# A change to a kernel

A Trainium2 kernel in raw Bass. Each change is traced through the code before it is run; then its result is given, and at the end why.

## The inputs

From the reference program:

~~~python
kernel_name = 'mk_vit_tower_d1_tok_img1024_r4_ce68cd'
~~~

The reference program's inputs, by name, type and shape:

~~~text
x: float32 [16, 256, 64, 2]
L0_tok_log_dt: float32 [256]
L0_tok_inv_A_real: float32 [256, 64]
L0_tok_A_imag: float32 [256, 64]
L0_tok_B_ri: float32 [256, 64, 2]
L0_attn_norm1_g: float32 [256]
L0_attn_norm1_b: float32 [256]
L0_attn_qkv_w: float32 [768, 256]
L0_attn_proj_w: float32 [256, 256]
L0_attn_proj_b: float32 [256]
L0_attn_norm2_g: float32 [256]
L0_attn_norm2_b: float32 [256]
L0_attn_fc1_w: float32 [1024, 256]
L0_attn_fc1_b: float32 [1024]
L0_attn_fc2_w: float32 [256, 1024]
L0_attn_fc2_b: float32 [256]
L0_ffn_Wq: float32 [256, 256]
L0_ffn_routers: float32 [255, 256]
L0_ffn_leaf_keys: float32 [256, 256]
L0_ffn_leaf_values: float32 [256, 256]
L0_ffn_Wout_w: float32 [256, 256]
L0_ffn_Wout_b: float32 [256]
~~~

## The kernel

This version passes the check below. Parts that the changes do not touch are left out, as marked.

~~~python
from contextlib import ExitStack
import concourse.bass as bass
from concourse import mybir
ALU = mybir.AluOpType
ACT = mybir.ActivationFunctionType
F32 = mybir.dt.float32
F32R = mybir.dt.float32r
P = 128
B, H, N, L = 16, 256, 64, 256
D = L
KD = D // P
HALVES = H // P
EPS = 1e-5
EPS_ATTN = 1e-6
NE = 8
NA = 8
# ... lines 17 to 23 stand in the diff
HEADS, HD = 16, 16
HPB = P // HD
QW = P + HPB
HID = 1024
JH = HID // P
TT = 4
GT = TT * P
GROUPS = B * H // GT
ORDER = (0, 2, 1, 3)
LAST = GROUPS - 1
# ... lines 34 to 47 stand in the diff
    with ExitStack() as ctx:
        def size(shape):
            n = 4
            for s in shape[1:]:
                n *= s
            return -(-n // 32) * 32
        cursor = [-(-nc.sbuf_base // 32) * 32]
        def sb(name, shape, dt=F32):
            t = nc.alloc_sbuf_tensor_at(name, shape, dt, offset=cursor[0])
            cursor[0] += size(shape)
            return t
# ... lines 59 to 62 left out
        def sem(name):
            s = ctx.enter_context(nc.semaphore(name))
            return s
        def lsem(name):
            s = sem(name)
            sems.append(s)
            return s
        h0 = sb("h0", [P, HALVES, B, D])
        mr = sb("mr", [P, 2, HALVES, B])
        kvm = sb("kvm", [P, B, KD, QW])
        const = sb("const", [P, P + P + HPB])
        ident, mask, mask8 = const[:, 0:P], const[:, P:2 * P], const[:, 2 * P:2 * P + HPB]
        ones = sb("ones", [P, P])
        halfpow = sb("halfpow", [P, 2, TT])
# ... lines 77 to 93 stand in the diff
        projh, projl = (sb(f"proj{x}", [P, KD, D], F32R) for x in "hl")
        fc1h, fc1l = (sb(f"fc1{x}", [P, KD, HID], F32R) for x in "hl")
        fc2h, fc2l = (sb(f"fc2{x}", [P, JH, D], F32R) for x in "hl")
        gateh, gatel = (sb(f"gate{x}", [P, KD, LEAVES], F32R) for x in "hl")
# ... lines 98 to 110 stand in the diff
        wqraw = sb("wqraw", [P, KD, D])
# ... lines 112 to 119 stand in the diff
        tokev = sb("tokev", [P, 2, CH // 2, SH])
        qkvh, qkvl = (sb(f"qkv{x}", [P, KD, 3 * D], F32R) for x in "hl")
        xh = sb("xh", [P, TT, D])
        bst1 = sb("bst1", [P, TT, 6])
        mv1 = sb("mv1", [P, TT, 2])
        pst1 = sb("pst1", [P, 4, TT])
        tables_at = cursor[0]
        yh, yl = (sb(f"y{x}", [P, 2, KD, GT], F32R) for x in "hl")
        qraw_at = cursor[0]
        qe = sb("qe", [P, KD, GT])
        qr = sb("qr", [P, KD, GT])
        qraw_end = cursor[0]
        ke = sb("ke", [P, 2, D])
        kr = sb("kr", [P, 2, D])
        kt = sb("kt", [P, 2, D])
        vt = sb("vt", [P, 2, KD, P + 1])
        phase1_end = cursor[0]
# ... lines 137 to 148 stand in the diff
        x1 = sb("x1", [P, TT, D])
        att = sb("att", [P, TT, D])
        zden = sb("zden", [P, TT * KD, HPB])
        zrec = sb("zrec", [P, TT * KD, HPB])
# ... lines 153 to 156 left out
        assert cursor[0] <= rest_at
# ... lines 158 to 166 left out
        th = sb("th", [P, TT, LEAVES])
        lpA = sb("lpA", [P, TT, LEAVES // 2])
        lpB = sb("lpB", [P, TT, LEAVES])
# ... lines 170 to 176 left out
        pst4 = sb("pst4", [P, 4, TT])
        assert max(cursor[0], phase1_end) <= nc.sbuf_usable_end, (cursor[0], phase1_end)
        PS = ps("PS", [P, 8, 512])
        def bank(b, w=512):
# ... lines 181 to 193 stand in the diff
        tokout = lsem("tokout")
        h0st = [lsem(f"h0st{i}") for i in range(2)]
        h0ld = [sem(f"h0ld{g}") for g in range(GROUPS)]
        ld_bias = sem("ld_bias")
        st1, r1done, xh1 = lsem("st1"), lsem("r1done"), lsem("xh1")
        yT, yaff, yhd, yld = lsem("yT"), lsem("yaff"), lsem("yhd"), lsem("yld")
        qmm, qact, qdone = lsem("qmm"), lsem("qact"), lsem("qdone")
        qst = [lsem(f"qst{i}") for i in range(KD)]
        kvmm, kvact, kdone = lsem("kvmm"), lsem("kvact"), lsem("kdone")
        ksmm, kvdone = lsem("ksmm"), lsem("kvdone")
        qfd = lsem("qfd")
        attmm, attdone, attT, attTh, attTl = (lsem(x) for x in ("attmm", "attdone", "attT", "attTh", "attTl"))
        x1done, x1b = lsem("x1done"), lsem("x1b")
        prmm, x2done, v2done, xh2done = (lsem(x) for x in ("prmm", "x2done", "v2done", "xh2done"))
        x2T, x2Thd, x2Tld, r2done = (lsem(x) for x in ("x2T", "x2Thd", "x2Tld", "r2done"))
        f1mm, gact, gldone, f2mm = (lsem(x) for x in ("f1mm", "gact", "gldone", "f2mm"))
        h1done, v4done, x4done, o1done = (lsem(x) for x in ("h1done", "v4done", "x4done", "o1done"))
        x4T, x4Thd, x4Tld, gtmm = (lsem(x) for x in ("x4T", "x4Thd", "x4Tld", "gtmm"))
# ... lines 212 to 217 stand in the diff
            pe.matmul(dst, ah, bh, start=start, stop=False, **kw)
            pe.matmul(dst, al, bh, start=False, stop=False, **kw)
# ... lines 220 to 232 stand in the diff
            sp.dma_start(fc1bias[:, :], fc1_b).then_inc(ld_const, 16)
            sp.dma_start(qkvraw[:, :, :], qkvT.rearrange("(k p) o -> p k o", p=P)).then_inc(ld_qkv, 16)
            for s in sems:
                sp.sem_inc(s, CREDIT)
            def load_c(it, par):
                n = 2 * it + par
                sp.wait_ge(c0done, CREDIT + n - 1)
                sp.wait_ge(wdone, CREDIT + 2 * (n - 1))
                sp.dma_start(craw[:, par, 0, :, :], c_ri[:, :, bass.ds(n * CH, CH), :].rearrange(
                    "r n h c -> (r n) h c")).then_inc(cld[par], 16)
# ... lines 243 to 277 stand in the diff
                sp.dma_start(dst[:, :], src.unsqueeze(0).to_broadcast([P, D])).then_inc(ld_bias, 16)
            def load_q(g):
                sp.wait_ge(attmm, CREDIT + g)
                for k in range(KD):
                    sp.dma_start(qf[:, k, :, :].rearrange("p t x -> p (t x)"),
                                 qs[k, :, bass.ds(g, 1), :].rearrange("p o x -> p (o x)")).then_inc(qfd, 16)
            def store_out(g):
                sp.wait_ge(outdone, CREDIT + 2 * (g + 1))
                for half in range(HALVES):
                    sp.dma_start(out[bass.ds(2 * g, 2), half * P:(half + 1) * P, :].rearrange("c p d -> p c d"),
                                 outb[:, 2 * half:2 * half + 2, :]).then_inc(outst, 16)
            for g in range(2):
                for k in range(KD):
                    sp.wait_ge(qst[k], CREDIT + 16 * (g + 1))
                load_q(g)
            for k in range(KD):
                sp.wait_ge(qst[k], CREDIT + 16 * GROUPS)
            load_q(2)
            with sp.Fori(2, GROUPS - 1) as g:
                load_q(g + 1)
                store_out(g - 2)
            store_out(GROUPS - 3)
            store_out(GROUPS - 2)
            store_out(GROUPS - 1)
            sp.wait_ge(outst, CREDIT + 32 * GROUPS)
        @block.gpsimd
        def _(pool):
            count = [0]
            def link(ins):
# ... lines 307 to 332 stand in the diff
                    apart(pool)
                    pool.tensor_tensor(w[:, par, :, :, 1:ND].rearrange("p h c d -> p d h c"), c, u,
                                       ALU.mult).then_inc(wdone, 1)
            def scales(u):
                pool.wait_ge(st1, CREDIT + 8 * (u + 1))
                pool.wait_ge(xh1, CREDIT + 6 * u)
                k = CREDIT + 3 * u
                v = mv1[:, :, 1]
                apart(pool)
                pool.tensor_scalar(pst1[:, 0, :], v, EPS, None, ALU.add).then_inc(r1done, 1)
# ... lines 343 to 349 stand in the diff
            for u in range(GROUPS):
                scales(u)
            pool.wait_ge(ld_bias, 16 * 3)
            def rows(bias):
                return bias[:, :].unsqueeze(1).to_broadcast([P, TT, D])
            def add_proj_bias(g):
                pool.wait_ge(x1done, CREDIT + 4 * (g + 1))
                pool.tensor_tensor(x1[:, :, :], x1[:, :, :], rows(pbias), ALU.add).then_inc(x1b, 1)
            def rstd(g, stats, per, mv, pst, used, uses, done):
                pool.wait_ge(stats, CREDIT + per * (g + 1))
                pool.wait_ge(used, CREDIT + uses * g)
                apart(pool)
                pool.tensor_scalar(pst[:, 0, :], mv[:, :, 1], EPS, None, ALU.add).then_inc(done, 1)
# ... lines 363 to 366 left out
            def residual(g):
# ... lines 368 to 373 left out
                pool.tensor_tensor(r_, h, x, ALU.add).then_inc(r2done, 1)
                pool.wait_ge(r2done, CREDIT + 2 * g + 1)
                apart(pool)
                pool.tensor_tensor(r, r, rows(fc2bias), ALU.add).then_inc(r2done, 1)
            def out_bias(g):
                pool.wait_ge(h1done, CREDIT + 11 * (g + 1))
                pool.wait_ge(outdone, CREDIT + 2 * g)
                pool.tensor_tensor(o1[:, :, :], h1[:, :, :], rows(woutbias), ALU.add).then_inc(o1done, 1)
# ... lines 382 to 392 left out
            for k in range(KD):
                pool.wait_ge(qst[k], CREDIT + 16 * GROUPS)
            turn(1, True, True)
            with pool.Fori(2, GROUPS) as it:
                turn(it, True, True)
# ... lines 398 to 431 stand in the diff
                for k in range(KD):
                    act.activation(bank(k), bank(k), ACT.Identity, bias=nrm[:, 1, k:k + 1],
                                   scale=nrm[:, 0, k:k + 1]).then_inc(yaff, 1)
                for k in range(KD):
                    act.wait_ge(yaff, CREDIT + KD * u + k + 1)
                    act.activation(yh[:, u % 2, k, :], bank(k), ACT.Copy).then_inc(yhd, 1)
            def q_parts(u, o):
                act.wait_ge(qmm, CREDIT + KD * u + o + 1)
                act.wait_ge(qst[o], CREDIT + 16 * u)
                act.activation(qe[:, o, :], bank(4 + o), ACT.Exp).then_inc(qact, 1)
                act.activation(qr[:, o, :], bank(4 + o), ACT.Relu).then_inc(qact, 1)
            def kv_parts(u, p):
# ... lines 444 to 447 left out
                act.wait_ge(ksmm, CREDIT + n - 1)
                act.activation(ke[:, p % 2, :], PS[:, b, 0:D], ACT.Exp).then_inc(kvact, 1)
                act.activation(kr[:, p % 2, :], PS[:, b, 0:D], ACT.Relu).then_inc(kvact, 1)
                act.activation(vt[:, p % 2, :, 0:P], PS[:, b, D:2 * D].rearrange("p (k c) -> p k c", k=KD),
# ... lines 452 to 464 stand in the diff
                token_out(it, 0)
                store_h0(it, 0)
                if more:
                    operands(it + 1, 0)
                    tables_out(it + 1, 0)
                token_out(it, 1)
                store_h0(it, 1)
            operands(0, 0)
            tables_out(0, 0)
            with act.Fori(0, PAIRS - 1) as it:
# ... lines 475 to 481 stand in the diff
                act.activation(gateh[:, k, :], PS[:, 4, k * LEAVES:(k + 1) * LEAVES], ACT.Copy).then_inc(act_set, 1)
            act.wait_ge(pe_set, 2)
            for k in range(KD):
                act.activation(leafh[:, k, :], PS[:, 5, k * D:(k + 1) * D], ACT.Copy, scale=2.0 ** -LEVELS).then_inc(
                    act_set, 1)
# ... lines 487 to 498 left out
            act.activation(fc2h[:, :, :], fc2raw[:, :, :], ACT.Copy).then_inc(act_set, 1)
            quarter(0, True)
            act.activation(fc1h[:, 0, :], fc1raw[:, 0, :], ACT.Copy, scale=nrm[:, 2, 0:1]).then_inc(act_set, 1)
            quarter(1, True)
            act.activation(fc1h[:, 1, :], fc1raw[:, 1, :], ACT.Copy, scale=nrm[:, 2, 1:2]).then_inc(act_set, 1)
            def high(dst, b, made, g, used, uses, done):
                act.wait_ge(made, CREDIT + g + 1)
                act.wait_ge(used, CREDIT + uses)
                for k in range(KD):
                    act.activation(dst(k), bank(b + k), ACT.Copy).then_inc(done, 1)
            def gelu(g, j):
                n = JH * g + j
                act.wait_ge(f1mm, CREDIT + n + 1)
                act.activation(bank(j % 2), bank(j % 2), ACT.Gelu, bias=fc1bias[:, j:j + 1]).then_inc(gact, 1)
                act.wait_ge(gact, CREDIT + 2 * n + 1)
                act.wait_ge(f2mm, CREDIT + n - 1)
                act.activation(gh[:, j % 2, :], bank(j % 2), ACT.Copy).then_inc(gact, 1)
            def remake_x1(g):
                act.wait_ge(x2done, CREDIT + 11 * g)
                for t in range(TT):
                    m, r = (mr[:, x, t // 2, bass.ds(2 * g + t % 2, 1)] for x in range(2))
                    h = h0[:, t // 2, bass.ds(2 * g + t % 2, 1), :].rearrange("p o d -> p (o d)")
                    act.activation(x1[:, t, :], h, ACT.Identity, bias=m, scale=r).then_inc(x1done, 1)
            def normalize(dst, x, pst, g, scale, used, uses, done):
                act.wait_ge(scale, CREDIT + 3 * (g + 1))
                act.wait_ge(used, CREDIT + uses)
                for t in range(TT):
                    act.activation(dst[:, t, :], x[:, t, :], ACT.Identity, bias=pst[:, 3, t:t + 1],
                                   scale=pst[:, 1, t:t + 1]).then_inc(done, 1)
            def turn(it, a, m, f):
# ... lines 529 to 545 left out
                if f:
                    act.wait_ge(gtmm, CREDIT + it - 1)
                    act.wait_ge(tree, CREDIT + 16 * (it - 2))
                    for b in range(2):
                        act.activation(th[:, 2 * b:2 * b + 2, :], bank(6 + b), ACT.Tanh, scale=0.5).then_inc(
# ... lines 551 to 572 left out
            act.wait_ge(dve_set, DVE_W2)
# ... lines 574 to 585 left out
            for k in range(KD):
                act.wait_ge(qst[k], CREDIT + 16 * GROUPS)
# ... lines 588 to 593 left out
        def _(dve):
            count = [0]
            def link(ins):
                count[0] += 1
                ins.then_inc(dve_set, 1)
                dve.wait_ge(dve_set, count[0])
            def tt(out_, a, b, op):
                link(dve.tensor_tensor(out_, a, b, op))
            link(dve.memset(sgn[0:N, 0:1], -1.0))
            link(dve.memset(sgn[N:P, 0:1], 1.0))
            link(dve.memset(sgn[0:N, 1:2], 2.0))
            link(dve.memset(sgn[N:P, 1:2], -2.0))
            link(dve.memset(ones[:, :], 1.0))
            link(dve.memset(halfpow[:, :, :], -0.5))
            link(dve.memset(Wb[:, :, :, :, 0], 0.0))
            dve.wait_ge(act_tab, 2)
# ... lines 610 to 643 stand in the diff
                tt(x_, x, wr, ALU.mult)
                tt(x_, x_, t, ALU.add)
                tt(t, x, wi, ALU.mult)
# ... lines 647 to 680 stand in the diff
                dve.wait_ge(h0ld[u], 2 * 16)
                dve.wait_ge(xh1, CREDIT + 6 * u)
                for t in range(TT):
                    dve.bn_stats(bst1[:, t, :], tile(u, t)).then_inc(st1, 1)
# ... lines 685 to 687 left out
            def norm1_apply(u):
# ... lines 689 to 691 left out
                for t in range(TT):
                    dve.tensor_scalar(xh[:, t, :], tile(u, t), mv1[:, t, 0:1], pst1[:, 3, t:t + 1],
                                      ALU.subtract, ALU.mult).then_inc(xh1, 1)
# ... lines 695 to 699 left out
            def y_low(u):
                dve.wait_ge(kvmm, CREDIT + TT * (u - 1))
                for k in range(KD):
                    dve.wait_ge(yhd, CREDIT + KD * u + k + 1)
                    dve.tensor_tensor(yl[:, u % 2, k, :], bank(k), yh[:, u % 2, k, :].bitcast(F32),
                                      ALU.subtract).then_inc(yld, 1)
            def q_elu(u, o):
                dve.wait_ge(qact, CREDIT + 2 * (KD * u + o + 1))
                dve.scalar_tensor_tensor(qe[:, o, :], qe[:, o, :], 1.0, qr[:, o, :], ALU.min,
                                         ALU.add).then_inc(qdone, 1)
            def k_elu(u, p):
# ... lines 711 to 713 left out
                dve.scalar_tensor_tensor(kt[:, p % 2, :], ke[:, p % 2, :], 1.0, kr[:, p % 2, :], ALU.min,
                                         ALU.add).then_inc(kdone, 1)
            def kv_mask(u, i):
                c = 2 * u + i
                dve.wait_ge(ksmm, CREDIT + 2 * (c + 1))
                new = PS[:, 6 if u >= EARLY else 6 + i, 0:KD * (P + 1)].rearrange("p (k x) -> p k x", k=KD)
                m = kvm[:, c, :, :]
                dve.tensor_tensor(m[:, :, 0:P], new[:, :, 0:P], mask.unsqueeze(1).to_broadcast([P, KD, P]),
# ... lines 722 to 738 stand in the diff
                tt(gatel[:, k, :], PS[:, 4, k * LEAVES:(k + 1) * LEAVES], gateh[:, k, :].bitcast(F32), ALU.subtract)
            dve.wait_ge(act_set, 6)
            for k in range(KD):
# ... lines 742 to 749 stand in the diff
            tt(projl[:, :, :], projraw[:, :, :], projh[:, :, :].bitcast(F32), ALU.subtract)
            def quarter(u):
                if u + 1 < GROUPS:
# ... lines 753 to 757 left out
                if u + 2 < GROUPS:
                    norm1_stats(u + 2)
                k_elu(u, 0)
                if u + 1 < GROUPS:
# ... lines 762 to 767 left out
            dve.wait_ge(act_set, 7)
# ... lines 769 to 771 left out
            for k in range(KD):
                dve.wait_ge(act_set, 8 + k)
# ... lines 774 to 778 left out
            def attention(g, banks=(4, 5, 6)):
# ... lines 780 to 782 left out
                for b in range(3):
                    n = min(3, TT * KD - 3 * b)
                    r = PS[:, banks[b], 0:n * QW].rearrange("p (r x) -> p r x", x=QW)
                    dve.tensor_scalar(zden[:, 3 * b:3 * b + n, :], r[:, :, P:QW], EPS_ATTN, None,
                                      ALU.add).then_inc(attdone, 1)
# ... lines 788 to 799 left out
            def low(dst, high, b, used, uses, hdone, g, done):
                dve.wait_ge(used, CREDIT + uses)
                for k in range(KD):
                    dve.wait_ge(hdone, CREDIT + KD * g + k + 1)
                    dve.tensor_tensor(dst(k), bank(b + k), high(k).bitcast(F32), ALU.subtract).then_inc(done, 1)
# ... lines 805 to 830 left out
            def leaf_probabilities(g, first, last):
# ... lines 832 to 839 left out
                for level in range(max(first, 1), last):
                    n = 2 ** level
                    src, dst = ((lpA, lpB), (lpB, lpA))[level % 2 == 0]
# ... lines 843 to 926 left out
            for k in range(KD):
                dve.wait_ge(qst[k], CREDIT + 16 * GROUPS)
            turn(1, True, True, False)
            with dve.Fori(2, GROUPS) as it:
                turn(it, True, True, True)
            turn(GROUPS, False, True, True)
            turn(GROUPS + 1, False, False, True)
        @block.tensor
        def _(pe):
            def tokens(it, par):
# ... lines 937 to 952 stand in the diff
                        mm = pe.transpose(PS[:, b + k, t * P:(t + 1) * P], src[:, t, k * P:(k + 1) * P], ident)
                mm.then_inc(done, 1)
            def y_transposes(u):
# ... lines 956 to 958 left out
            def q_products(u, o):
# ... lines 960 to 962 left out
                for k in range(KD):
                    w = slice(o * P, (o + 1) * P)
                    mm = three(pe, bank(4 + o), qkvh[:, k, w], qkvl[:, k, w], yh[:, u % 2, k, :], yl[:, u % 2, k, :],
                               k == 0, k == KD - 1)
                mm.then_inc(qmm, 1)
            def kv_products(u, p):
                b = 2 + p % 2
                x = slice(ORDER[p] * P, (ORDER[p] + 1) * P)
                pe.wait_ge(kvact, CREDIT + 3 * (TT * u + p - 1))
                for k in range(KD):
                    mm = three(pe, bank(b), yh[:, u % 2, k, x], yl[:, u % 2, k, x], qkvh[:, k, D:3 * D],
                               qkvl[:, k, D:3 * D], k == 0, k == KD - 1)
                mm.then_inc(kvmm, 1)
            def kv_sums(u, p):
# ... lines 977 to 979 left out
                pe.wait_ge(kvdone, CREDIT + (2 * (2 * u + p // 2) if u >= EARLY else 2 * (2 * (u - 1) + p // 2 + 1)))
                for k in range(KD):
                    mm = pe.matmul(PS[:, 6 if u >= EARLY else 6 + p // 2, k * (P + 1):(k + 1) * (P + 1)], kt[:, p % 2, k * P:(k + 1) * P],
# ... lines 983 to 993 stand in the diff
                                   routraw[:, k, :], start=k == 0, stop=k == KD - 1)
            mm.then_inc(pe_set, 1)
            for o in range(KD):
                for k in range(KD):
                    mm = pe.matmul(PS[:, 5, o * D:(o + 1) * D], leafraw[:, k, o * P:(o + 1) * P], woutraw[:, k, :],
                                   start=k == 0, stop=k == KD - 1)
# ... lines 1000 to 1009 stand in the diff
            def quarter(u):
                q_products(u, 0)
                if u > 0:
# ... lines 1013 to 1017 left out
                if u + 1 < GROUPS:
# ... lines 1019 to 1026 left out
            def attention(g, banks=(4, 5, 6)):
# ... lines 1028 to 1030 left out
                for t in range(TT):
                    for k in range(KD):
                        r = t * KD + k
                        kv = kvm[:, bass.ds(2 * g + t % 2, 1), k, :].rearrange("p o x -> p (o x)")
                        mm = pe.matmul(PS[:, banks[r // 3], (r % 3) * QW:(r % 3 + 1) * QW], qf[:, k, t, :], kv,
                                       start=True, stop=True)
                mm.then_inc(attmm, 1)
            def rows_out(b, ah, al, wh, wl, done):
                for t in range(TT):
                    x = slice(t * P, (t + 1) * P)
                    for k in range(KD):
                        mm = three(pe, PS[:, b + t // 2, (t % 2) * D:(t % 2 + 1) * D], ah[:, k, x], al[:, k, x],
                                   wh[:, k, :], wl[:, k, :], k == 0, k == KD - 1)
                mm.then_inc(done, 1)
            def fc1(g, j):
# ... lines 1046 to 1052 left out
                for k in range(KD):
                    xh_, xl_ = (x[:, buf, k, :].rearrange("p o t -> p (o t)") for x in (x2Th, x2Tl))
                    mm = three(pe, bank(j % 2), fc1h[:, k, w], fc1l[:, k, w], xh_, xl_, k == 0, k == KD - 1)
                mm.then_inc(f1mm, 1)
            def fc2(g, j):
# ... lines 1058 to 1062 left out
                for t in range(TT):
                    x = slice(t * P, (t + 1) * P)
                    mm = three(pe, PS[:, 2 + t // 2, (t % 2) * D:(t % 2 + 1) * D], gh[:, j % 2, x],
                               gl[:, j % 2, x], fc2h[:, j, :], fc2l[:, j, :], j == 0 and t % 2 == 0,
                               j == JH - 1, skip_group_check=True)
                mm.then_inc(f2mm, 1)
# ... lines 1069 to 1207 left out
~~~

## The check

Each version is built for the chip and then run in the instruction-level simulator with its race detector on. The run must end, and the outputs must be finite and agree with the reference within bounds. A version can fail by a data race, a semaphore race, a deadlock, NaN or inf, wrong values, a read of memory that it has not written, or a refusal by the build. The simulator fills memory that was never written with NaN and refuses most reads of bytes that still belong to an earlier tile.

## Change 1, to the kernel above

~~~diff
--- before.py
+++ after.py
@@ -17,7 +17,7 @@
 ND = 4
 SH = NA * NE
 CH = 16
-SUB = 8
+EX = NE - 1
 CHUNKS = H // CH
 PAIRS = CHUNKS // 2
 LOGS = 8
@@ -34,14 +34,14 @@
 EARLY = LAST - 1
 LEVELS = 8
 LEAVES = 256
-DVE_POWERS = 18 + 4 * (LOGS - 1)
-DVE_U = DVE_POWERS + 2 + 6 * 3
-DVE_TABLES = DVE_U + 6 + 3
-DVE_ROUT = DVE_TABLES + 1
-DVE_ALL = DVE_ROUT + 2
-DVE_W1 = DVE_ALL + 2 * KD + 1
+DVE_Z = 7 + 9
+DVE_POWERS = DVE_Z + 3 + 2 * (LOGS - 2)
+DVE_U = DVE_POWERS + 6 * 3
+DVE_TABLES = DVE_U + 1
+DVE_ALL = DVE_TABLES + 2
+DVE_W1 = DVE_ALL + 2 * KD
 DVE_W2 = DVE_W1 + 2 + KD
-POOL_TABLES = 16
+POOL_TABLES = 1 + 3 * 6
 CREDIT = 64
 def vit_tower(nc, logdt, inv_ar, a_im, b_ri, c_ri, n1g, n1b, qkvT, projT, proj_b, n2g, n2b, fc1T, fc1_b,
               fc2T, fc2_b, wq, routersT, leafT, woutT, wout_b, consts, out):
@@ -77,17 +77,18 @@
         fc1bias = sb("fc1bias", [P, JH])
         nrm = sb("nrm", [P, 4, KD])
         shared = cursor[0]
-        Er = sb("Er", [P, H, NE])
-        Ei = sb("Ei", [P, H, NE])
+        Er = sb("Er", [P, H, EX])
+        Ei = sb("Ei", [P, H, EX])
         XY = sb("XY", [P, H, 2, NA])
         X, Y = XY[:, :, 0, :], XY[:, :, 1, :]
         U = sb("U", [P, 2, ND - 1, H])
         prods_at = cursor[0]
-        prods = sb("prods", [P, 2, 2, SUB, SH])
-        after_prods = cursor[0] + 2 * 1024
+        M = sb("M", [P, 2, CH, NA, NE])
+        Mb = sb("Mb", [P, CH, NA, EX])
+        after_prods = cursor[0]
         cursor[0] = prods_at
-        pw = sb("pw", [P, 4, 2, H])
-        pwc = sb("pwc", [P, 1, 2, H])
+        pw = sb("pw", [P, 3, 2, H])
+        ui = sb("ui", [P, ND - 1, H])
         assert cursor[0] <= after_prods
         weights_end = after_prods
         cursor[0] = shared
@@ -98,13 +99,6 @@
         leafh, leafl = (sb(f"leaf{x}", [P, KD, D], F32R) for x in "hl")
         assert cursor[0] <= weights_end
         cursor[0] = weights_end
-        setup_at = cursor[0]
-        pwb = sb("pwb", [P, 3, 2, H])
-        sb("spare", [P, 2560])
-        tE = sb("tE", [P, H, NE // 2])
-        sb("spare2", [P, KD, 3 * D])
-        rest_at = cursor[0]
-        cursor[0] = setup_at
         fc1raw = sb("fc1raw", [P, KD, HID])
         fc2raw = sb("fc2raw", [P, JH, D])
         projraw = sb("projraw", [P, KD, D])
@@ -112,8 +106,7 @@
         routraw = sb("routraw", [P, KD, LEAVES])
         leafraw = sb("leafraw", [P, KD, LEAVES])
         woutraw = sb("woutraw", [P, KD, D])
-        assert cursor[0] <= rest_at
-        cursor[0] = rest_at
+        rest_at = cursor[0]
         sgn = sb("sgn", [P, 2])
         Wa, Wb = (sb(f"W{x}", [P, 2, CH, B, ND]) for x in "ab")
         craw = sb("craw", [P, 2, 2, CH, B])
@@ -137,12 +130,16 @@
         cursor[0] = qraw_at
         qkvraw = sb("qkvraw", [P, KD, 3 * D])
         assert cursor[0] <= qraw_end
+        cursor[0] = qraw_end
+        pwb = sb("pwb", [P, 3, 2, H])
+        tE = sb("tE", [P, H, 3])
+        phase1_end = max(phase1_end, cursor[0])
         cursor[0] = tables_at
         ldt = sb("ldt", [P, H])
         iar = sb("iar", [P, H])
         aim = sb("aim", [P, H])
         btab = sb("btab", [P, 2, H])
-        base = sb("base", [P, 10, H])
+        base = sb("base", [P, 11, H])
         assert cursor[0] <= qraw_at
         cursor[0] = weights_end
         qf = sb("qf", [P, KD, TT, P])
@@ -181,13 +178,15 @@
             return PS[:, b, 0:w]
         h0s = nc.dram_tensor("h0_scratch", [H, B, ND, SH], F32, kind="Internal").ap()
         qs = nc.dram_tensor("q_scratch", [KD, P, GROUPS, GT], F32, kind="Internal").ap()
-        ld_tab, ld_qkv, ld_const, ld_w2 = sem("ld_tab"), sem("ld_qkv"), sem("ld_const"), sem("ld_w2")
+        ld_exp, ld_aim, ld_b = sem("ld_exp"), sem("ld_aim"), sem("ld_b")
+        ld_qkv, ld_const, ld_w2 = sem("ld_qkv"), sem("ld_const"), sem("ld_w2")
         act_tab, dve_set, pool_set, pe_set = sem("act_tab"), sem("dve_set"), sem("pool_set"), sem("pe_set")
         act_set = sem("act_set")
         cld = [lsem(f"cld{i}") for i in range(2)]
         c0done = lsem("c0done")
         xyld = lsem("xyld")
-        pw_out = sem("pw_out")
+        pw_out, e_out, u_out, b_out = sem("pw_out"), sem("e_out"), sem("u_out"), sem("b_out")
+        m0done = lsem("m0done")
         wdone = lsem("wdone")
         vdone = lsem("vdone")
         tokmm = lsem("tokmm")
@@ -212,6 +211,12 @@
         thdone, tree, lT, lThd, lTld = (lsem(x) for x in ("thdone", "tree", "lT", "lThd", "lTld"))
         lvmm, outdone, outst = (lsem(x) for x in ("lvmm", "outdone", "outst"))
         block = ctx.enter_context(nc.Block())
+        def power(j):
+            if j < 3:
+                return [pw[:, j, x, :] for x in range(2)]
+            if j < 6:
+                return [pwb[:, j - 3, x, :] for x in range(2)]
+            return [U[:, 0, j - 6, :], ui[:, j - 6, :]]
         def apart(eng):
             eng.sem_inc(paces, 1)
         def three(pe, dst, ah, al, bh, bl, start, stop, **kw):
@@ -220,13 +225,13 @@
             return pe.matmul(dst, ah, bl, start=False, stop=stop, **kw)
         @block.sync
         def _(sp):
-            sp.dma_start(ldt[:, :], logdt.unsqueeze(0).to_broadcast([P, H])).then_inc(ld_tab, 16)
-            for r in range(2):
-                rows = slice(r * N, (r + 1) * N)
-                sp.dma_start(iar[rows, :], inv_ar).then_inc(ld_tab, 16)
-                sp.dma_start(aim[rows, :], a_im).then_inc(ld_tab, 16)
-                sp.dma_start(btab[rows, 0, :], b_ri[r]).then_inc(ld_tab, 16)
-                sp.dma_start(btab[rows, 1, :], b_ri[1 - r]).then_inc(ld_tab, 16)
+            halves = [slice(r * N, (r + 1) * N) for r in range(2)]
+            sp.dma_start(ldt[:, :], logdt.unsqueeze(0).to_broadcast([P, H])).then_inc(ld_exp, 16)
+            for rows in halves:
+                sp.dma_start(iar[rows, :], inv_ar).then_inc(ld_exp, 16)
+            for r, rows in enumerate(halves):
+                sp.dma_start(btab[rows, 0, :], b_ri[r]).then_inc(ld_b, 16)
+                sp.dma_start(btab[rows, 1, :], b_ri[1 - r]).then_inc(ld_b, 16)
             sp.dma_start(const[:, :], consts).then_inc(ld_const, 16)
             for n, v in enumerate((n1g, n1b, n2g, n2b)):
                 sp.dma_start(nrm[:, n, :], v).then_inc(ld_const, 16)
@@ -243,35 +248,40 @@
                 for r in range(2):
                     sp.dma_start(craw[r * N:(r + 1) * N, par, 1, :, :],
                                  c_ri[1 - r, :, bass.ds(n * CH, CH), :]).then_inc(cld[par], 16)
-            def load_h0(half):
-                for par in range(2):
-                    sp.wait_ge(h0st[par], CREDIT + 16 * (PAIRS // 2) * (half + 1))
-                for g in range(GROUPS):
-                    sp.dma_start(h0[:, half, 2 * g:2 * g + 2, :],
-                                 h0s[half * P:(half + 1) * P, 2 * g:2 * g + 2].rearrange(
-                                     "h c d a -> h c (d a)")).then_inc(h0ld[g], 16)
+            def load_h0(half, g):
+                sp.dma_start(h0[:, half, 2 * g:2 * g + 2, :],
+                             h0s[half * P:(half + 1) * P, 2 * g:2 * g + 2].rearrange(
+                                 "h c d a -> h c (d a)")).then_inc(h0ld[g], 16)
             def load_weight(dst, src):
                 sp.dma_start(dst, src.rearrange("(k p) o -> p k o", p=P)).then_inc(ld_w2, 16)
-            with sp.Fori(0, PAIRS // 2 + 1) as it:
-                for par in range(2):
-                    load_c(it, par)
-            load_c(PAIRS // 2 + 1, 0)
-            load_h0(0)
-            load_c(PAIRS // 2 + 1, 1)
-            sp.wait_ge(dve_set, DVE_TABLES)
-            sp.wait_ge(pool_set, POOL_TABLES)
+            for par in range(2):
+                load_c(0, par)
+            sp.wait_ge(pool_set, 1)
             load_weight(routraw[:, :, 0:LEAVES - 1], routersT)
-            load_weight(wqraw[:, :, :], wq)
-            load_c(PAIRS // 2 + 2, 0)
-            load_weight(leafraw[:, :, :], leafT)
-            load_weight(woutraw[:, :, :], woutT)
-            load_c(PAIRS // 2 + 2, 1)
-            load_weight(fc1raw[:, :, :], fc1T)
-            load_c(PAIRS // 2 + 3, 0)
-            load_weight(projraw[:, :, :], projT)
-            load_c(PAIRS // 2 + 3, 1)
-            load_weight(fc2raw[:, :, :], fc2T)
-            load_h0(1)
+            for dst, src in ((wqraw, wq), (leafraw, leafT), (woutraw, woutT), (fc1raw, fc1T), (projraw, projT),
+                             (fc2raw, fc2T)):
+                load_weight(dst[:, :, :], src)
+            for n in range(2, CHUNKS - 5):
+                load_c(n // 2, n % 2)
+            load_c((CHUNKS - 5) // 2, (CHUNKS - 5) % 2)
+            for par in range(2):
+                sp.wait_ge(h0st[par], CREDIT + 16 * (PAIRS // 2))
+            load_h0(0, 0)
+            load_c((CHUNKS - 4) // 2, (CHUNKS - 4) % 2)
+            load_h0(0, 1)
+            load_h0(0, 2)
+            load_c((CHUNKS - 3) // 2, (CHUNKS - 3) % 2)
+            load_h0(0, 3)
+            load_h0(0, 4)
+            load_c((CHUNKS - 2) // 2, (CHUNKS - 2) % 2)
+            load_h0(0, 5)
+            load_h0(0, 6)
+            load_c((CHUNKS - 1) // 2, (CHUNKS - 1) % 2)
+            load_h0(0, 7)
+            for par in range(2):
+                sp.wait_ge(h0st[par], CREDIT + 16 * PAIRS)
+            for g in range(GROUPS):
+                load_h0(1, g)
             sp.wait_ge(dve_set, DVE_W2)
             sp.wait_ge(act_set, 9)
             for dst, src in ((pbias, proj_b), (fc2bias, fc2_b), (woutbias, wout_b)):
@@ -307,26 +317,26 @@
                 count[0] += 1
                 ins.then_inc(pool_set, 1)
                 pool.wait_ge(pool_set, count[0])
-            link(pool.memset(Er[:, :, 0], 1.0))
-            link(pool.memset(Ei[:, :, 0], 0.0))
+            link(pool.memset(routraw[:, :, LEAVES - 1:LEAVES], 0.0))
+            def rotated(outr, outi, ar, ai, br, bi, t):
+                link(pool.tensor_tensor(outr, ar, br, ALU.mult))
+                link(pool.tensor_tensor(t, ai, bi, ALU.mult))
+                link(pool.tensor_tensor(outr, outr, t, ALU.subtract))
+                link(pool.tensor_tensor(outi, ar, bi, ALU.mult))
+                link(pool.tensor_tensor(t, ai, br, ALU.mult))
+                link(pool.tensor_tensor(outi, outi, t, ALU.add))
             pool.wait_ge(dve_set, DVE_POWERS)
-            link(pool.tensor_copy(Er[:, :, 1], pw[:, 0, 0, :]))
-            link(pool.tensor_copy(Ei[:, :, 1], pw[:, 0, 1, :]))
-            for j, m in ((1, 2), (2, 4)):
-                wr, wi = (pw[:, j, x, :].unsqueeze(2).to_broadcast([P, H, m]) for x in range(2))
-                er, ei, t = Er[:, :, 0:m], Ei[:, :, 0:m], tE[:, :, 0:m]
-                er2, ei2 = Er[:, :, m:2 * m], Ei[:, :, m:2 * m]
-                link(pool.tensor_tensor(er2, er, wr, ALU.mult))
-                link(pool.tensor_tensor(t, ei, wi, ALU.mult))
-                link(pool.tensor_tensor(er2, er2, t, ALU.subtract))
-                link(pool.tensor_tensor(ei2, er, wi, ALU.mult))
-                link(pool.tensor_tensor(t, ei, wr, ALU.mult))
-                link(pool.tensor_tensor(ei2, ei2, t, ALU.add))
+            rotated(Er[:, :, 2], Ei[:, :, 2], pw[:, 0, 0, :], pw[:, 0, 1, :], pw[:, 1, 0, :], pw[:, 1, 1, :],
+                    tE[:, :, 0])
+            rotated(U[:, 0, 2, :], ui[:, 2, :], U[:, 0, 0, :], ui[:, 0, :], U[:, 0, 1, :], ui[:, 1, :], tE[:, :, 0])
+            pool.wait_ge(e_out, 6)
+            wr, wi = (pw[:, 2, x, :].unsqueeze(2).to_broadcast([P, H, 3]) for x in range(2))
+            rotated(Er[:, :, 4:7], Ei[:, :, 4:7], Er[:, :, 0:3], Ei[:, :, 0:3], wr, wi, tE[:, :, :])
             assert count[0] == POOL_TABLES, count[0]
             def rotate(it, par):
                 n = 2 * it + par
                 pool.wait_ge(cld[par], CREDIT + 48 * (it + 1))
-                pool.wait_ge(tokmm, CREDIT + 2 * (n - 1))
+                pool.wait_ge(tokmm, CREDIT + n - 1)
                 for x, w in enumerate((Wa, Wb)):
                     c = craw[:, par, x, :, :].unsqueeze(1).to_broadcast([P, ND - 1, CH, B])
                     u = U[:, x, :, bass.ds(n * CH, CH)].unsqueeze(3).to_broadcast([P, ND - 1, CH, B])
@@ -343,7 +353,7 @@
                 pool.tensor_scalar(pst1[:, 1, :], v, 1.0 + EPS, EPS * EPS, ALU.mult, ALU.add).then_inc(r1done, 1)
                 pool.wait_ge(r1done, k + 2)
                 pool.tensor_tensor(pst1[:, 2:4, :], pst1[:, 0:2, :], halfpow[:, :, :], ALU.pow).then_inc(r1done, 1)
-            pool.wait_ge(dve_set, DVE_TABLES)
+            pool.wait_ge(u_out, 3)
             with pool.Fori(0, PAIRS) as it:
                 for par in range(2):
                     rotate(it, par)
@@ -398,34 +408,63 @@
             turn(GROUPS, False, True)
         @block.scalar
         def _(act):
-            act.wait_ge(ld_tab, 16 * 9)
+            for r in range(2):
+                act.dma_start(aim[r * N:(r + 1) * N, :], a_im).then_inc(ld_aim, 16)
+            zi, omz, t0, den, m = (base[:, k, :] for k in (3, 4, 5, 6, 9))
+            act.wait_ge(ld_exp, 16 * 3)
             act.activation(base[:, 0, :], ldt[:, :], ACT.Exp).then_inc(act_tab, 1)
             act.activation(base[:, 1, :], iar[:, :], ACT.Exp).then_inc(act_tab, 1)
+            act.wait_ge(dve_set, 9)
+            act.activation(t0, zi, ACT.Square).then_inc(act_tab, 1)
+            act.wait_ge(dve_set, 10)
+            act.activation(den, omz, ACT.Square).then_inc(act_tab, 1)
+            act.wait_ge(ld_b, 16 * 4)
+            act.activation(X[:, :, 0], btab[:, 0, :], ACT.Copy, scale=sgn[:, 1:2]).then_inc(b_out, 1)
+            act.activation(Y[:, :, 0], btab[:, 1, :], ACT.Copy, scale=-2.0).then_inc(b_out, 1)
+            act.wait_ge(dve_set, DVE_Z)
+            act.activation(PS[:, 0, 0:H], pw[:, 0, 0, :], ACT.Square).then_inc(act_tab, 1)
+            act.activation(m, pw[:, 0, 1, :], ACT.Square).then_inc(act_tab, 1)
+            act.wait_ge(dve_set, DVE_Z + 3)
+            for j in range(1, LOGS - 1):
+                act.wait_ge(act_tab, 6 + 2 * (j - 1))
+                act.activation(base[:, 9 + j % 2, :], base[:, 10 - j % 2, :], ACT.Square).then_inc(act_tab, 1)
+                if j > 1:
+                    act.wait_ge(dve_set, DVE_Z + 3 + 2 * (j - 1))
+                act.activation(PS[:, 0, 0:H], power(j)[0], ACT.Square).then_inc(act_tab, 1)
             act.wait_ge(dve_set, DVE_POWERS)
             for j in range(3):
-                act.activation(PS[:, 5 + j, :], pwb[:, j, :, :].rearrange("p x h -> p (x h)"),
+                act.activation(bank((6, 7, 1)[j]), pwb[:, j, :, :].rearrange("p x h -> p (x h)"),
                                ACT.Copy).then_inc(pw_out, 1)
+            for e, j in ((0, 0), (1, 1), (3, 2)):
+                for x, t in enumerate((Er, Ei)):
+                    act.activation(t[:, :, e], pw[:, j, x, :], ACT.Copy).then_inc(e_out, 1)
+            for d in range(ND - 1):
+                if d == 2:
+                    act.wait_ge(pool_set, 1 + 2 * 6)
+                act.activation(U[:, 1, d, :], ui[:, d, :], ACT.Copy, scale=sgn[:, 0:1]).then_inc(u_out, 1)
             act.wait_ge(ld_qkv, 16)
             act.wait_ge(ld_const, 16 * 6)
             act.activation(qkvh[:, :, :], qkvraw[:, :, :], ACT.Copy).then_inc(act_set, 1)
             def operands(it, par):
                 n = 2 * it + par
                 act.wait_ge(cld[par], CREDIT + 48 * (it + 1))
-                act.wait_ge(tokmm, CREDIT + 2 * (n - 1))
+                act.wait_ge(tokmm, CREDIT + n - 1)
                 act.activation(Wa[:, par, :, :, 0], craw[:, par, 0, :, :], ACT.Copy).then_inc(c0done, 1)
             def tables_out(it, par):
                 n = 2 * it + par
-                act.wait_ge(vdone, CREDIT + 6 * (n - 1))
+                act.wait_ge(vdone, CREDIT + 3 * n - 4)
                 act.activation(bank(7 - par, D),
                                XY[:, bass.ds(n * CH, CH), :, :].rearrange("p h x a -> p (h x a)"),
                                ACT.Copy).then_inc(xyld, 1)
+                act.wait_ge(tokmm, CREDIT + n - 1)
+                apart(act)
+                act.activation(M[:, par, :, :, 0], X[:, bass.ds(n * CH, CH), :], ACT.Copy).then_inc(m0done, 1)
             def token_out(it, par):
                 n = 2 * it + par
                 act.wait_ge(h0st[par], CREDIT + 16 * it)
-                for s in range(2):
-                    act.wait_ge(tokmm, CREDIT + 2 * n + s + 1)
-                    act.activation(tokev[:, par, s * SUB // 2:(s + 1) * SUB // 2, :].rearrange("p g a -> p (g a)"),
-                                   bank(s, D), ACT.Copy).then_inc(tokout, 1)
+                act.wait_ge(tokmm, CREDIT + n + 1)
+                act.activation(tokev[:, par, :, :].rearrange("p g a -> p (g a)"), bank(par), ACT.Copy).then_inc(
+                    tokout, 1)
             def y_high(u):
                 act.wait_ge(yT, CREDIT + u + 1)
                 act.wait_ge(kvmm, CREDIT + TT * (u - 1))
@@ -452,13 +491,15 @@
                                ACT.Copy).then_inc(kvact, 1)
             def store_h0(it, par):
                 n = 2 * it + par
-                act.wait_ge(tokout, CREDIT + 2 * (n + 1))
+                act.wait_ge(tokout, CREDIT + n + 1)
                 act.dma_start(h0s[bass.ds(n * CH, CH)].rearrange("(g f) c d a -> (f c d) g a", f=2),
                               tokev[:, par, :, :]).then_inc(h0st[par], 16)
             def store_q(u, k):
                 act.wait_ge(qdone, CREDIT + KD * u + k + 1)
                 act.dma_start(qs[k, :, u, :], qe[:, k, :]).then_inc(qst[k], 16)
             act.wait_ge(dve_set, DVE_U)
+            act.wait_ge(pool_set, POOL_TABLES)
+            act.wait_ge(u_out, 3)
             def chunks(it, more):
                 operands(it, 1)
                 tables_out(it, 1)
@@ -475,7 +516,7 @@
                 chunks(it, True)
             chunks(PAIRS - 1, False)
             act.wait_ge(ld_w2, 16 * 7)
-            act.wait_ge(vdone, CREDIT + 6 * CHUNKS)
+            act.wait_ge(vdone, CREDIT + 3 * CHUNKS)
             act.activation(projh[:, :, :], projraw[:, :, :], ACT.Copy).then_inc(act_set, 1)
             act.wait_ge(pe_set, 1)
             for k in range(KD):
@@ -610,34 +651,32 @@
             dt, ea = base[:, 0, :], base[:, 1, :]
             zr, zi, omz, t0, den, t1, nr = (base[:, k, :] for k in range(2, 9))
             link(dve.scalar_tensor_tensor(zr, ea, -0.5, dt, ALU.mult, ALU.mult))
+            dve.wait_ge(ld_aim, 16 * 2)
             link(dve.scalar_tensor_tensor(zi, aim[:, :], 0.5, dt, ALU.mult, ALU.mult))
             link(dve.tensor_scalar(omz, zr, -1.0, 1.0, ALU.mult, ALU.add))
-            tt(t0, zi, zi, ALU.mult)
-            tt(den, omz, omz, ALU.mult)
+            link(dve.scalar_tensor_tensor(nr, zr, 1.0, omz, ALU.add, ALU.mult))
+            dve.wait_ge(act_tab, 4)
             tt(den, den, t0, ALU.add)
+            tt(nr, nr, t0, ALU.subtract)
             link(dve.reciprocal(t1, den))
-            link(dve.scalar_tensor_tensor(nr, zr, 1.0, omz, ALU.add, ALU.mult))
-            tt(nr, nr, t0, ALU.subtract)
             tt(pw[:, 0, 0, :], nr, t1, ALU.mult)
             link(dve.scalar_tensor_tensor(pw[:, 0, 1, :], zi, 2.0, t1, ALU.mult, ALU.mult))
-            def power(j):
-                if j < 3:
-                    return [pw[:, j, x, :] for x in range(2)]
-                if j < 6:
-                    return [pwb[:, j - 3, x, :] for x in range(2)]
-                return [U[:, 0, j - 6, :], pwc[:, 0, 0, :]] if j == 6 else [U[:, 0, j - 6, :], pw[:, 3, 1, :]]
-            for j in range(LOGS - 1):
+            assert count[0] == DVE_Z, count[0]
+            link(dve.scalar_tensor_tensor(pw[:, 1, 1, :], pw[:, 0, 0, :], 2.0, pw[:, 0, 1, :], ALU.mult, ALU.mult))
+            dve.wait_ge(act_tab, 6)
+            tt(pw[:, 1, 0, :], PS[:, 0, 0:H], base[:, 9, :], ALU.subtract)
+            tt(base[:, 10, :], PS[:, 0, 0:H], base[:, 9, :], ALU.add)
+            for j in range(1, LOGS - 1):
                 (wr, wi), (dr, di) = power(j), power(j + 1)
-                tt(t0, wr, wr, ALU.mult)
-                tt(t1, wi, wi, ALU.mult)
-                tt(dr, t0, t1, ALU.subtract)
                 link(dve.scalar_tensor_tensor(di, wr, 2.0, wi, ALU.mult, ALU.mult))
+                dve.wait_ge(act_tab, 6 + 2 * j)
+                link(dve.scalar_tensor_tensor(dr, PS[:, 0, 0:H], 2.0, base[:, 9 + j % 2, :], ALU.mult, ALU.subtract))
             assert count[0] == DVE_POWERS, count[0]
-            link(dve.tensor_scalar(X[:, :, 0], btab[:, 0, :], sgn[:, 1:2], None, ALU.mult))
-            link(dve.tensor_scalar(Y[:, :, 0], btab[:, 1, :], -2.0, None, ALU.mult))
+            dve.wait_ge(b_out, 2)
             for j, m in ((0, 1), (1, 2), (2, 4)):
                 dve.wait_ge(pw_out, j + 1)
-                wr, wi = (PS[:, 5 + j, x * H:(x + 1) * H].unsqueeze(2).to_broadcast([P, H, m]) for x in range(2))
+                wr, wi = (PS[:, (6, 7, 1)[j], x * H:(x + 1) * H].unsqueeze(2).to_broadcast([P, H, m])
+                          for x in range(2))
                 t = PS[:, 2:4, :].rearrange("p b x -> p (b x)")[:, 0:H * m].rearrange("p (h m) -> p h m", m=m)
                 x, y, x_, y_ = X[:, :, 0:m], Y[:, :, 0:m], X[:, :, m:2 * m], Y[:, :, m:2 * m]
                 tt(t, y, wi, ALU.mult)
@@ -647,34 +686,32 @@
                 tt(y_, y, wr, ALU.mult)
                 tt(y_, y_, t, ALU.subtract)
             assert count[0] == DVE_U, count[0]
-            (ar, ai), (br, bi) = power(6), power(7)
-            cr = U[:, 0, 2, :]
-            tt(t0, ar, br, ALU.mult)
-            tt(t1, ai, bi, ALU.mult)
-            tt(cr, t0, t1, ALU.subtract)
-            tt(t0, ar, bi, ALU.mult)
-            tt(t1, ai, br, ALU.mult)
-            tt(nr, t0, t1, ALU.add)
-            for d, i in enumerate((ai, bi, nr)):
-                link(dve.tensor_scalar(U[:, 1, d, :], i, sgn[:, 0:1], None, ALU.mult))
+            dve.wait_ge(ld_const, 16 * 6)
+            dve.wait_ge(pe_set, 3)
+            tt(fc1bias[:, :], fc1bias[:, :], PS[:, 0, 0:JH], ALU.add)
             assert count[0] == DVE_TABLES, count[0]
             def products(it, par):
                 n = 2 * it + par
                 dve.wait_ge(xyld, CREDIT + n + 1)
-                for s in range(2):
-                    q = 2 * n + s
-                    dve.wait_ge(tokmm, CREDIT + q - 1)
-                    xy = PS[:, 7 - par, s * P:(s + 1) * P].rearrange("p (h x a) -> p h x a", h=SUB, x=2)
-                    for r, e in enumerate((Er, Ei)):
-                        x = xy[:, :, r, :].unsqueeze(3).to_broadcast([P, SUB, NA, NE])
-                        w = e[:, bass.ds(q * SUB, SUB), :].unsqueeze(2).to_broadcast([P, SUB, NA, NE])
-                        to = prods[:, s, r, :, :] if r else PS[:, 2 + s, :].rearrange(
-                            "p (h x) -> p h x", h=SUB)
-                        dve.tensor_tensor(to.rearrange("p h (a e) -> p h a e", a=NA), x, w,
-                                          ALU.mult).then_inc(vdone, 1)
-                    dve.wait_ge(vdone, CREDIT + 3 * q + 2)
-                    one = PS[:, 2 + s, :].rearrange("p (h x) -> p h x", h=SUB)
-                    dve.tensor_tensor(prods[:, s, 0, :, :], one, prods[:, s, 1, :, :], ALU.add).then_inc(vdone, 1)
+                dve.wait_ge(tokmm, CREDIT + n - 1)
+                dve.wait_ge(vdone, CREDIT + 3 * n)
+                xy = PS[:, 7 - par, 0:D].rearrange("p (h x a) -> p h x a", h=CH, x=2)
+                Ma = PS[:, 2:4, :].rearrange("p b x -> p (b x)")[:, 0:CH * NA * EX].rearrange(
+                    "p (h a e) -> p h a e", h=CH, a=NA)
+                for r, (e, to) in enumerate(((Er, Ma), (Ei, Mb[:, :, :, :]))):
+                    x = xy[:, :, r, :].unsqueeze(3).to_broadcast([P, CH, NA, EX])
+                    w = e[:, bass.ds(n * CH, CH), :].unsqueeze(2).to_broadcast([P, CH, NA, EX])
+                    dve.tensor_tensor(to, x, w, ALU.mult).then_inc(vdone, 1)
+                dve.wait_ge(vdone, CREDIT + 3 * n + 2)
+                dve.tensor_tensor(M[:, par, :, :, 1:NE], Ma, Mb[:, :, :, :], ALU.add).then_inc(vdone, 1)
+            dve.wait_ge(pool_set, POOL_TABLES)
+            with dve.Fori(0, PAIRS) as it:
+                for par in range(2):
+                    products(it, par)
+            link(dve.tensor_copy(vt[:, :, :, P], ones[:, 0:2 * KD].rearrange("p (a k) -> p a k", a=2)))
+            dve.wait_ge(act_set, 1)
+            tt(qkvl[:, :, :], qkvraw[:, :, :], qkvh[:, :, :].bitcast(F32), ALU.subtract)
+            assert count[0] == DVE_ALL
             def tile(u, t):
                 return h0[:, t // 2, 2 * u + t % 2, :]
             def norm1_stats(u):
@@ -722,17 +759,6 @@
                                   ALU.mult).then_inc(kvdone, 1)
                 dve.tensor_tensor(m[:, :, P:QW], new[:, :, P:P + 1].to_broadcast([P, KD, HPB]),
                                   mask8.unsqueeze(1).to_broadcast([P, KD, HPB]), ALU.mult).then_inc(kvdone, 1)
-            dve.wait_ge(pool_set, POOL_TABLES)
-            with dve.Fori(0, PAIRS) as it:
-                for par in range(2):
-                    products(it, par)
-            dve.wait_ge(ld_w2, 16 * 7)
-            link(dve.memset(routraw[:, :, LEAVES - 1:LEAVES], 0.0))
-            assert count[0] == DVE_ROUT
-            link(dve.tensor_copy(vt[:, :, :, P], ones[:, 0:2 * KD].rearrange("p (a k) -> p a k", a=2)))
-            dve.wait_ge(act_set, 1)
-            tt(qkvl[:, :, :], qkvraw[:, :, :], qkvh[:, :, :].bitcast(F32), ALU.subtract)
-            assert count[0] == DVE_ALL
             norm1_stats(0)
             dve.wait_ge(act_set, 4)
             for k in range(KD):
@@ -742,8 +768,6 @@
                 link(dve.scalar_tensor_tensor(leafl[:, k, :], PS[:, 5, k * D:(k + 1) * D], 2.0 ** -LEVELS,
                                               leafh[:, k, :].bitcast(F32), ALU.mult, ALU.subtract))
             norm1_apply(0)
-            dve.wait_ge(pe_set, 3)
-            tt(fc1bias[:, :], fc1bias[:, :], PS[:, 6, 0:JH], ALU.add)
             assert count[0] == DVE_W1
             norm1_stats(1)
             y_low(0)
@@ -937,16 +961,16 @@
                 n = 2 * it + par
                 pe.wait_ge(wdone, CREDIT + 2 * (n + 1))
                 pe.wait_ge(c0done, CREDIT + n + 1)
-                for s in range(2):
-                    pe.wait_ge(tokout, CREDIT + 2 * n + s - 1)
-                    pe.wait_ge(vdone, CREDIT + 3 * (2 * n + s + 1))
-                    for i in range(SUB):
-                        rows = slice(64 * (i % 2), 64 * (i % 2) + 64)
-                        dst = PS[rows, s, (i // 2) * SH:(i // 2 + 1) * SH]
-                        for x, w in enumerate((Wa, Wb)):
-                            mm = pe.matmul(dst, w[:, par, s * SUB + i, :, :].rearrange("p c d -> p (c d)"),
-                                           prods[:, s, 0, i, :], start=x == 0, stop=x == 1)
-                    mm.then_inc(tokmm, 1)
+                pe.wait_ge(m0done, CREDIT + n + 1)
+                pe.wait_ge(tokout, CREDIT + n - 1)
+                pe.wait_ge(vdone, CREDIT + 3 * (n + 1))
+                for i in range(CH):
+                    rows = slice(64 * (i % 2), 64 * (i % 2) + 64)
+                    dst = PS[rows, par, (i // 2) * SH:(i // 2 + 1) * SH]
+                    for x, w in enumerate((Wa, Wb)):
+                        mm = pe.matmul(dst, w[:, par, i, :, :].rearrange("p c d -> p (c d)"),
+                                       M[:, par, i, :, :].rearrange("p a e -> p (a e)"), start=x == 0, stop=x == 1)
+                mm.then_inc(tokmm, 1)
             def transposes(src, b, done):
                 for k in range(KD):
                     for t in range(TT):
@@ -983,11 +1007,10 @@
                                    vt[:, p % 2, k, :], start=p % 2 == 0 and k == 0, stop=p % 2 == 1,
                                    skip_group_check=True)
                 mm.then_inc(ksmm, 1)
-            with pe.Fori(0, PAIRS) as it:
-                for par in range(2):
-                    tokens(it, par)
             pe.wait_ge(ld_w2, 16 * 7)
-            pe.wait_ge(dve_set, DVE_ROUT)
+            pe.wait_ge(pool_set, 1)
+            pe.wait_ge(ld_const, 16 * 6)
+            pe.wait_ge(dve_set, DVE_POWERS)
             for o in range(KD):
                 for k in range(KD):
                     mm = pe.matmul(PS[:, 4, o * LEAVES:(o + 1) * LEAVES], wqraw[:, k, o * P:(o + 1) * P],
@@ -1000,10 +1023,13 @@
             mm.then_inc(pe_set, 1)
             for j in range(JH):
                 for k in range(KD):
-                    mm = pe.matmul(PS[:, 6, j:j + 1], fc1raw[:, k, j * P:(j + 1) * P], nrm[:, 3, k:k + 1],
+                    mm = pe.matmul(PS[:, 0, j:j + 1], fc1raw[:, k, j * P:(j + 1) * P], nrm[:, 3, k:k + 1],
                                    start=k == 0, stop=k == KD - 1)
             mm.then_inc(pe_set, 1)
-            pe.wait_ge(tokout, CREDIT + 2 * CHUNKS)
+            with pe.Fori(0, PAIRS) as it:
+                for par in range(2):
+                    tokens(it, par)
+            pe.wait_ge(tokout, CREDIT + CHUNKS)
             y_transposes(0)
             pe.wait_ge(dve_set, DVE_W1)
             pe.wait_ge(act_set, 6)
~~~

### Trace

1. Hunks in order, without judgement.
 - Constants: `SUB` goes and `EX = 7` arrives; the `dve_set` and `pool_set` milestones are recomputed.
 - Buffers: `Er`/`Ei` shrink to 7 columns; `prods` becomes `M` (two parities) and `Mb`; `pw` (3 rows) and `ui` overlay them; `pwb` and `tE` move to `qraw_end`; `base` grows to 11 rows.
 - Semaphores: `ld_tab` splits into `ld_exp`, `ld_aim`, `ld_b`; `e_out`, `u_out`, `b_out`, `m0done` are added.
 - sp: weights load early, and `load_h0` is per group.
 - pool: the memset of `routraw`'s last column, plus three `rotated` calls.
 - act: squares through bank 0, power copies to banks 6, 7, 1, table fills, `M` column 0, one token copy per chunk.
 - dve: a shorter power recurrence, products over 16 channels, `fc1bias` before the loop.
 - pe: setup products before the token loop, the bias product in bank 0, tokens in bank `par`.

2. DVE counts. Seven memsets come first. Then zr 8, zi 9, omz 10, nr 11, den 12, nr 13, t1 14, pw real 15, pw imaginary 16, which equals `DVE_Z = 16`. The next three (imaginary of power 1, its real part, `base[:, 10]`) give 19. Six trips of two give 31, and `DVE_POWERS = 16 + 3 + 12 = 31`. Eighteen table steps give 49, the bias makes 50, and the copy plus `qkvl` makes 52 = `DVE_ALL`. The asserts hold. Pool: 1 + 3·6 = 19, as asserted.

3. Are the first squares ordered? act waits for 9 before reading `zi` and for 10 before reading `omz`. These raise `act_tab` to 3 and 4, and dve waits for 4 before `tt(den, den, t0, ALU.add)`. The rewrite of `nr` is linked. `PS[:, 0, 0:H]` and `m = base[:, 9]` follow `DVE_Z` and raise `act_tab` to 5 and 6; dve waits for 6. Each PSUM operation takes only one tensor from PSUM. This part closes on those waits.

4. Does the new recurrence compute the same powers? With w0 = a + ib, bank 0 holds a² and `base[:, 9]` holds b². Then `tt(pw[:, 1, 0, :], PS[:, 0, 0:H], base[:, 9, :], ALU.subtract)` gives a² − b², which is right. `tt(base[:, 10, :], PS[:, 0, 0:H], base[:, 9, :], ALU.add)` stores |w0|² in row 10. The later steps use Re(w²) = 2·Re(w)² − |w|², so trip j needs |w_j|².

5. Trip j = 1 on act: `act.activation(base[:, 9 + j % 2, :], base[:, 10 - j % 2, :], ACT.Square)`. The destination is row 9 + 1 = 10 and the source is row 10 − 1 = 9. Row 9 still holds b², since nothing wrote it after act's square. So row 10 becomes b⁴ and |w0|² is overwritten before anyone reads it. dve at j = 1 computes `PS·2.0 − base[:, 9 + j % 2]`, that is 2·Re(w1)² − b⁴, where |w0|⁴ is required. This is a wrong formula, on every schedule.

6. Later trips: j = 2 writes row 9 from row 10, giving b⁸; j = 3 writes row 10 from row 9, giving b¹⁶; j = 6 ends at b¹²⁸. The rows stay powers of b. The sum was needed in row 9, the row that j = 1 reads. The mistake is purely of data.

7. Are those accesses at least ordered? At j = 1 act has waited for 19. At j = 2 the square waits for `act_tab` 8, and the row 9 it overwrites was last read at count 19. At j = 3 row 10 was read by dve at 21, which act awaited at j = 2 before rewriting bank 0. No race precedes the bad value.

8. How large does it get? Take a mode with small b and a near 1 (small time step, small imaginary part). w1 is near 1 and b⁴ near 0, so power 2 has real part 2 instead of 1. Then 2·2² = 8, 2·8² = 128, 2·128² = 2¹⁵, 2·(2¹⁵)² = 2³¹, and 2·(2³¹)² = 2⁶³. `U` takes powers 6 and 7 and their product, up to 2⁹⁴. `X`, `Y` take powers 3, 4, 5: up to 2²⁵ together. `Er` adds a factor near 2. Token values therefore reach towards 2¹²⁰ times the b and c factors. That may stay finite in fp32, but its square does not.

9. Where is it squared? `dve.bn_stats(bst1[:, t, :], tile(u, t))` takes a variance over a row that holds all four `d` blocks. Any value above about 2⁶⁴ makes the variance inf. If the run went on, `pst1` would receive inf, whose power −0.5 is 0, or NaN if a difference of infinities forms. The drawn ranges of `logdt` and `a_im` are not printed; they may damp the growth and leave a plain mismatch.

10. Remaining places: the overlay. `pw` takes 6144 bytes and `ui` 3072, total 9216. `M` takes 8192 and `Mb` 3584, total 11776, so the assert holds. act first writes `M` after `DVE_U`, `POOL_TABLES` and `u_out` 3, so all readers of `pw` and `ui` are done. dve writes `Mb` after `xyld`, which act issues behind those waits. `pwb` under `ke`, `kr` and beyond was last read by act's copies, before the loop.

11. Banks: the power copies use 6, 7, 1, and the scratch `t` uses 2 and 3. pe setup uses 4, 5 and 0, and waits for `DVE_POWERS`, after which nothing else reads the squares in bank 0. The bias result is read after `pe_set` 3. Tokens rewrite bank 0 only after `vdone`, which dve raises behind that read. Table reloads of banks 7 and 6 wait for `vdone` of `3n − 4`: the second product of chunk n − 2, the last reader of that bank. This closes.

12. Loop gates. Chunk 0: tokens need `m0done` 65, `vdone` 67, `c0done` 65, `wdone` 66. Chunk 2: `M` parity 0 is rewritten after `tokmm` 65, chunk 0 finished. Chunk 15: `vdone` 112, `tokout` 78, chunk 13 evacuated. The sp order loads `routraw` after `pool_set` 1, and its 255 columns are disjoint from the memset. Pool's first instruction waits on nothing, so no cycle appears. `load_c` at n = 11 precedes the wait on `h0st` for eight chunks per half, which chunks 0 to 7 satisfy.

13. Weighing: scheduling, space and counts hold in the printed lines. The certain fault is `base[:, 10]` being overwritten by the square of row 9. Its growth by repeated doubling and squaring most likely reaches inf in the first norm's variance before any comparison with the reference; if the inputs damp it, wrong values remain. The forecast is a failure by inf or NaN, with a finite mismatch second.

Verdict before the run: it produces NaN or inf (chance of passing: 4 in 100).

### Result

The version produced NaN or inf.

~~~text
NonfiniteError: bst1_90 has 256 nonfinite elements, 33.33333333333333%
~~~

## Trying a fix

Steps 4, 5 and 9 hold. The message's 256 nonfinite elements are 33.33 % of 768, one `[P, 6]` output in `bst1`: two columns of six, consistent with its overflowing variance terms. One repair is to put |w0|² into row 9, which trip 1 squares.

~~~diff
--- before.py
+++ after.py
@@ -666,5 +666,5 @@
             dve.wait_ge(act_tab, 6)
             tt(pw[:, 1, 0, :], PS[:, 0, 0:H], base[:, 9, :], ALU.subtract)
-            tt(base[:, 10, :], PS[:, 0, 0:H], base[:, 9, :], ALU.add)
+            tt(base[:, 9, :], PS[:, 0, 0:H], base[:, 9, :], ALU.add)
             for j in range(1, LOGS - 1):
                 (wr, wi), (dr, di) = power(j), power(j + 1)
~~~

The real part of power 1 reads row 9 before the linked in-place sum, and act waits for `DVE_Z + 3` before squaring it. Row 10 then holds |w1|², row 9 |w2|², and so on. Counts and space are unchanged. The remaining risk is rounding: 2·Re(w)² − |w|² can amplify an error about fourfold per trip, and the bounds are not printed. A hidden fault in later code is the smaller risk. A pass is likely. Chance of passing: 87 in 100.

The patched version passed the check.

The run confirms that the sum stored in row 9 gives values within the bounds; the patched version was not run on a chip. It cures the fault and gives up nothing of the change: waits, counts and space stay as they were. The pass covers the rounding risk of the forecast only for the drawn inputs. It neither measures the intermediate powers nor shows which elements of `bst1` were nonfinite; that they fill two columns is inferred from their count.

## Why change 1 failed

The rule that decides is the identity Re(w²) = 2·Re(w)² − |w|², used by the code's own step: the subtracted row has to carry |w|² of the power w that the step squares. Before the change each trip formed `tt(t0, wr, wr, ALU.mult)` and `tt(t1, wi, wi, ALU.mult)` afresh, so no term had to survive from one trip to the next. The accesses are ordered by semaphores and the arithmetic is itself wrong, so a chip would compute wrong powers too (not run).

The trace in hindsight. Steps 4 and 5 decided it, and step 6 already named row 9 as the place where the sum was needed. Recounted, 16, 19, 31, 49, 50 and 52 on `dve_set`, 19 on `pool_set`, and 9216 against 11776 bytes all stand. One clause of step 7 is false: row 9 was not last read at count 19, since act's own square in trip 1 reads it later. The wait for `act_tab` 8 covers that read, so the step's conclusion stands. The result settles the doubt of step 9 about the unprinted ranges of `logdt` and `a_im`: the drawn values do lead to nonfinite statistics at the first norm. The growth in step 8 was worked for an assumed small b, and its exact sizes were not measured. The trace named no second fault, and the patched version showed none.

To carry over. When a recurrence is rewritten to carry a term in two alternating rows, work the first trip by hand: check that the row it squares is the row the setup filled with that term, and that the consumer reads the row just written.
